# A change to a kernel

A Trainium2 kernel in raw Bass. Each change is traced through the code before it is run; then its result is given, and at the end why.

## The inputs

From the reference program:

~~~python
kernel_name = 'mk_xattn_seq_d4_seqx_r8_3a2d96'
~~~

The reference program's inputs, by name, type and shape:

~~~text
x: float32 [8, 100, 128]
ctx_1024: float32 [8, 1444, 128]
mask_Bx1xSxS2_bf0: bool [8, 1, 100, 1444]
L0_xattn_wq: float32 [128, 128]
L0_xattn_wk: float32 [128, 128]
L0_xattn_wv: float32 [128, 128]
L0_xattn_wo: float32 [128, 128]
L0_xattn_bo: float32 [128]
L0_xattn_gq: float32 [128]
L0_xattn_gkv: float32 [128]
L1_xattn_Wq: float32 [128, 128]
L1_xattn_bq: float32 [128]
L1_xattn_Wk: float32 [128, 128]
L1_xattn_bk: float32 [128]
L1_xattn_Wv: float32 [128, 128]
L1_xattn_bv: float32 [128]
L1_xattn_Wo: float32 [128, 128]
L1_xattn_bo: float32 [128]
L1_xattn_gamma: float32 [128]
L1_xattn_beta: float32 [128]
L2_xattn_Wq: float32 [128, 128]
L2_xattn_bq: float32 [128]
L2_xattn_Wk: float32 [128, 128]
L2_xattn_bk: float32 [128]
L2_xattn_Wv: float32 [128, 128]
L2_xattn_bv: float32 [128]
L2_xattn_W1: float32 [512, 128]
L2_xattn_b1: float32 [512]
L2_xattn_W2: float32 [128, 512]
L2_xattn_b2: float32 [128]
L2_xattn_ln_g: float32 [128]
L2_xattn_ln_b: float32 [128]
L3_xattn_Wq: float32 [128, 128]
L3_xattn_bq: float32 [128]
L3_xattn_Wk: float32 [128, 128]
L3_xattn_bk: float32 [128]
L3_xattn_Wv: float32 [128, 128]
L3_xattn_bv: float32 [128]
L3_xattn_ln_gamma: float32 [128]
L3_xattn_ln_beta: float32 [128]
~~~

## The kernel

This version passes the check below. Parts that the changes do not touch are left out, as marked.

~~~python
from contextlib import ExitStack
import numpy as np
import concourse.bass as bass
from concourse import mybir
F32 = mybir.dt.float32
F16 = mybir.dt.float16
BF16 = mybir.dt.bfloat16
U8 = mybir.dt.uint8
I32 = mybir.dt.int32
ALU = mybir.AluOpType
ACT = mybir.ActivationFunctionType
AX = mybir.AxisListType.X
B, S, D = 8, 100, 128
KEYS = 1444
H, DH = 16, 8
T, HT = 4, 4
QW = HT * S
FF = 512
NCH = 12
LONG = KEYS - (KEYS // NCH) * NCH
ROWS = [KEYS // NCH + (c < LONG) for c in range(NCH)]
COL = [sum(ROWS[:c]) for c in range(NCH + 1)]
SPANS = [(0, 4, ROWS[0]), (4, NCH, ROWS[4])]
GROUPS = [range(0, 4), range(4, 8), range(8, 12)]
SCALE = float(DH) ** -0.5
# ... lines 26 to 32 stand in the diff
TWO_ONES = float(np.ones(2, np.float16).view(np.float32)[0])
ROW = {n: i for i, n in enumerate(
    ["gq", "bo0", "bv1", "bo1", "g1", "b1", "bv2", "g2", "b2", "ff2", "bv3", "g3", "b3"])}
COLC = {n: i for i, n in enumerate(["gkv", "bk1", "bk2", "bk3", "bq2", "ffb0", "ffb1", "ffb2", "ffb3"])}
NG = [3, 3, 0, 3]
STEPS = [T * NCH, T * NCH, 0, T * NCH]
EPS = [1e-6, 1e-5, 1e-5, 1e-6]
NSTEP = NCH * T
AT = {"ct0": 0, "ct1": 3, "ct2": 6, "O": 7, "k0": 9, "OT": 11, "k1": 12, "wo": 14, "k2": 15, "xT": 17, "q": 19,
      "v0": 22, "v1": 24, "v2": 26, "mk0": 28, "mk1": 30, "mk2": 32, "mt0": 36, "mt1": 37, "mn": 41}
# ... lines 43 to 55 stand in the diff
    def __init__(self, layer, batch):
        self.L, self.batch = layer, batch
        self.par = batch % 2
        self.third = (B * (layer if layer < 2 else 2) + batch) % 3
    def rows_of(self, tile):
        return tile[:, self.batch, :]
def build(nc, ctx_in, x_in, mask_in, w_qkv, w_o, w_1, w_2, rows_in, cols_in, bq_in, headmask_in, heads_in, ident_in,
          causal_in, out):
    with ExitStack() as es:
        def sb(name, shape, dt=F32):
            return es.enter_context(nc.sbuf_tensor(name, shape, dt))
        def psum(name, banks=1):
            return es.enter_context(nc.psum_tensor(name, [128, 512 * banks], F32))
        wq = sb("wq", [128, 4, T, PARTS])
        wk = sb("wk", [128, 4, D])
        wv = sb("wv", [128, 4, D])
        wo = sb("wo", [128, 2, D])
        w1 = sb("w1", [128, FF])
        w2 = sb("w2", [128, FF // 128, D])
        wq16 = sb("wq16", [128, 2, 4, T, PARTS], F16)
        wk16 = sb("wk16", [128, 2, 4, D], F16)
        wv16 = sb("wv16", [128, 2, 4, D], F16)
        rows = sb("rows", [S, len(ROW), D])
        cols = sb("cols", [128, len(COLC)])
        bq = sb("bq", [PARTS, 4, T])
        bqs = sb("bqs", [PARTS, 4, T])
        headmask = sb("headmask", [PARTS, 3])
        headmask16 = sb("headmask16", [PARTS, 2], F16)
        ident = sb("ident", [128, 128])
        ident16 = sb("ident16", [128, 128], F16)
# ... lines 86 to 88 left out
        heads = sb("heads", [128, H])
        bq2 = sb("bq2", [128, 1])
# ... lines 91 to 94 left out
        maskflag = sb("maskflag", [1, 1], I32)
# ... lines 96 to 100 left out
        maskmax = sb("maskmax", [128, 2, NCH, S], BF16)
# ... lines 102 to 106 left out
        ctf = sb("ctf", [128, KEYS])
        ct = sb("ct", [128, 2, 2, KEYS], F16)
        kf = sb("kf", [128, KEYS])
        kp = sb("kp", [128, 2, KEYS], F16)
        krep = sb("krep", [PARTS, 2, T, KEYS], F16)
        vx = sb("vx", [128, 2, NCH * PAIRS, VW])
        xcur = sb("xcur", [S, D])
        xT = sb("xT", [128, 2, S], F16)
        qf = sb("qf", [PARTS, T, S])
        qs = sb("qs", [PARTS, T, S], F16)
        qx = sb("qx", [PARTS, 3, T, 2, S], F16)
        mx = sb("mx", [128, 2, T * QW], F16)
        mneg = sb("mneg", [S, H], F16)
        mrow = sb("mrow", [H, S], F16)
        probs = sb("probs", [128, PR, QW])
        osb = sb("osb", [128, QW])
        osum = sb("osum", [S, 2, H])
        oatt = sb("oatt", [S, 2, D])
        oT = sb("oT", [128, S])
# ... lines 126 to 133 left out
        cx2 = sb("cx2", [128, 2, S])
        k2 = sb("k2", [128, S])
        q2 = sb("q2", [128, S])
        v2 = sb("v2", [S, H, DH + 1])
        kbd2 = sb("kbd2", [128, H, S])
        sc2 = sb("sc2", [S, H, S])
        max2 = sb("max2", [S, H])
        pT2 = sb("pT2", [S, H, S])
        att2 = sb("att2", [S, D])
        aT2 = sb("aT2", [128, S])
        hT = sb("hT", [128, FF // 128, S])
        outsb = sb("outsb", [S, D])
        kept = nc.dram_tensor("kept", (2, 128, 2, KEYS), F16, kind="Internal").ap()
# ... lines 147 to 153 stand in the diff
            "ctx_loaded": [32, 32, 0, 32], "row_power": [1, 0, 0, 0], "ctx_normal": [1, 0, 0, 0],
            "ct_filled": G, "ct_read": G, "ct_lo": G, "k_filled": G, "k_read": G, "k_lo": G,
            "x_copied": one, "xT_filled": one, "x_hi": one, "x_lo": one, "q_filled": one, "q_read": one,
            "q_parts": one, "q_spread": one, "v_filled": G, "v_ready": G,
# ... lines 158 to 160 left out
            "m_ready": [2, 2, 0, 2], "mn_filled": one, "mrow_ready": one, "mrow_in": [32, 32, 0, 32],
            "sexp_ready": STEPS, "probs_ready": STEPS, "pv_done": STEPS,
            "acc_copied": one, "o_filled": one, "o_read": one, "o_normal": [0, 1, 0, 0], "oT_filled": no2,
            "oT_ready": no2, "wo_filled": no2, "wo_read": no2,
# ... lines 165 to 172 left out
        for name, per in {"nat2_in": 32, "cx2_filled": 1, "cx2_read": 1, "kqv2_filled": 1, "kqv2_read": 1,
                          "kbd2_ready": 1, "s2_filled": 4, "s2_read": 4, "max2_ready": 1, "less2_ready": 1,
                          "exp2_ready": 1, "pt2_filled": 4, "pt2_read": 4, "o2_filled": 1, "o2_read": 1,
                          "var2_ready": 1, "rstd2_ready": 1, "att2_ready": 1, "at2_filled": 1, "at2_read": 1,
                          "h2_filled": 1, "h2_read": 4, "w2_filled": 1, "w2_read": 1, "x2_next": 1, "own_2": 7}.items():
            PER[name] = [0, 0, per, 0]
        setup_names = ["const_in", "pool_ready", "ones_ready", "acc_zero", "wk_ready", "x_ready", "rest_ready", "x_power", "x_root", "setup",
                       "mask_in_all", "mask_counted", "flag_filled", "flag_ready"]
        sem = {name: es.enter_context(nc.semaphore(name)) for name in list(PER) + setup_names}
        READ = {"xT": ("x_lo", 1), "q": ("q_read", 1), "mn": ("mrow_ready", 1), "O": ("o_read", 1),
                "mt0": ("m_ready", 1), "mt1": ("m_ready", 2), "OT": ("oT_ready", 1), "wo": ("wo_read", 1), "cx2": ("cx2_read", 1), "kqv2": ("kqv2_read", 1),
                "o2": ("o2_read", 1), "at2": ("at2_read", 1), "h2": ("h2_read", 4), "w2": ("w2_read", 1)}
        for t in range(T):
            READ[f"s2{t}"] = ("s2_read", t + 1)
            READ[f"pt2{t}"] = ("pt2_read", t + 1)
        for g in range(3):
            READ[f"ct{g}"] = ("ct_read", g + 1)
            READ[f"k{g}"] = ("k_read", g + 1)
            READ[f"v{g}"] = ("v_ready", g + 1)
            READ[f"mk{g}"] = ("mask_ready", g + 1)
# ... lines 193 to 200 left out
        def max_tile(s, j):
            u, i = (s.top, j + LEAD) if j + LEAD < NSTEP else (s.prep, j + LEAD - NSTEP)
            return (u, i) if u is not None else None
        class Stage:
            def __init__(self, load=None, prep=None, top=None, exp=None, post=None):
                self.load, self.prep, self.top, self.exp, self.post = load, prep, top, exp, post
                self.att2, self.ff2 = [Unit(2, u.batch) if u is not None and u.L == 3 else None
# ... lines 208 to 211 left out
            return Stage(unit(n + 3), unit(n + 2), unit(n + 1), unit(n), unit(n - 1))
        def pipeline(units, run, first=-3, last=None):
            n = first
            last = len(units) if last is None else last
# ... lines 216 to 224 stand in the diff
                if use == "flag":
                    pe.wait_ge(sem["flag_ready"], 1)
                else:
                    pe.wait_ge(*at(READ[use][0], u, READ[use][1]))
# ... lines 229 to 233 left out
        def _(sp):
# ... lines 235 to 239 left out
            def load(u):
                src = batch_of(ctx_in, u)
# ... lines 242 to 244 left out
                sp.dma_start(nat[0:full, :, :], src[0:full * NCH * D].rearrange("(p c d) -> p c d", c=NCH, d=D)
                             ).then_inc(sem["ctx_loaded"], 16)
                sp.dma_start(nat[full:full + 1, 0:LONG, :], src[full * NCH * D:KEYS * D].rearrange("(b c d) -> b c d", b=1, d=D)
                             ).then_inc(sem["ctx_loaded"], 16)
            def load2(u):
                src = batch_of(ctx_in, u)
# ... lines 251 to 254 left out
                sp.dma_start(nat2[:, :], src[0:S * D].rearrange("(s d) -> s d", d=D)).then_inc(sem["nat2_in"], 16)
            def keep_keys(u, g):
                _, c0, n, _ = groups()[g]
                sp.wait_ge(*at("k_lo", u, g + 1))
                sp.wait_ge(*at(f"krep_in{g}", u, PER[f"krep_in{g}"][u.L] * -1))
                sp.dma_start(kept[u.par, :, :, c0:c0 + n], kp[:, :, c0:c0 + n]).then_inc(sem[f"k_kept{g}"], 16)
            def replicate(u, g, before, steps):
                _, c0, n, _ = groups()[g]
# ... lines 263 to 267 left out
                for i in range(2):
                    for j, part in enumerate((0, 0, 1)):
# ... lines 270 to 281 left out
            def maximum_row(u):
                sp.wait_ge(*at("mrow_ready", u, 1))
                for i in range(2):
                    at_row = STRIP * i + KROWS
                    sp.dma_start(qx[at_row:at_row + 1, u.third, :, :, :].rearrange("o t f s -> o (t f) s"),
                                 mrow[H // 2 * i:H // 2 * i + H // 2, :]).then_inc(sem["mrow_in"], 16)
            def store(u):
                dst = batch_of(out, u)
# ... lines 290 to 293 left out
            def stage(s, n):
# ... lines 295 to 300 left out
                if s.prep is not None and s.prep.L == 1:
                    src = batch_of(mask_in, s.prep)
# ... lines 303 to 318 left out
            def load_constants():
                for dst, src in ((ident[:, :], ident_in[0]), (xall[:, :, :], x_in.rearrange("b s d -> s b d")),
# ... lines 321 to 328 left out
                    sp.dma_start(dst, src).then_inc(sem["const_in"], 16)
# ... lines 330 to 338 left out
        def _(pool):
            def low_part(u, g, src, dst, reads, done):
                _, c0, n, _ = groups()[g]
# ... lines 342 to 357 left out
            def spread(u, before):
                if before is not None:
                    pool.wait_ge(*at("sexp_ready", before, NSTEP))
# ... lines 361 to 366 left out
            def squares(u):
                pool.wait_ge(*at("ctx_loaded", u, 32))
                for c0, c1, r in SPANS:
                    last = pool.tensor_tensor(sq[0:r, c0:c1, :], nat[0:r, c0:c1, :], nat[0:r, c0:c1, :], ALU.mult)
                last.then_inc(sem["squares_ready"], 1)
            def normalise(u):
                pool.wait_ge(*at("row_power", u, 1))
                for c0, c1, r in SPANS:
                    last = pool.tensor_tensor(rinv[0:r, c0:c1], ssq[0:r, c0:c1], half[0:r, c0:c1], ALU.pow)
                last.then_inc(sem["own_rinv"], 1)
                pool.wait_ge(*at("own_rinv", u, 1))
                for c0, c1, r in SPANS:
                    last = pool.tensor_tensor(nat[0:r, c0:c1, :], nat[0:r, c0:c1, :],
                                              rinv[0:r, c0:c1].unsqueeze(2).broadcast_to([r, c1 - c0, D]), ALU.mult)
                last.then_inc(sem["ctx_normal"], 1)
            def stage(s, n):
                if s.prep is not None:
                    for g in range(3):
                        low_part(s.prep, g, ctf, ct[:, s.prep.par], "ct_read", "ct_lo")
                if s.att2 is not None:
                    spread2(s.att2)
                if s.prep is not None:
                    for g in range(3):
                        low_part(s.prep, g, kf, kp, "k_read", "k_lo")
# ... lines 391 to 403 left out
            for i in range(2):
                pool.memset(vx[:, i, :, :], 0.0).then_inc(sem["pool_ready"], 1)
                pool.wait_ge(sem["pool_ready"], 2 + 2 * i)
                pool.memset(vx[:, i, :, :].rearrange("p a (f e) -> p a f e", f=2)[:, :, :, DH:DH + 1], 1.0
                            ).then_inc(sem["pool_ready"], 1)
                pool.wait_ge(sem["pool_ready"], 3 + 2 * i)
            pool.memset(v2[:, :, DH:DH + 1], 1.0).then_inc(sem["pool_ready"], 1)
            pool.wait_ge(sem["x_power"], 1)
            pool.tensor_tensor(rinvx[:, :], ssqx[:, :], half[0:S, 0:B], ALU.pow).then_inc(sem["x_root"], 1)
            pipeline(UNITS, stage, first=-2)
# ... lines 414 to 422 stand in the diff
                               at("ctx_loaded", u, PER["ctx_loaded"][u.L]))
                ps = begin(f"ct{g}", u)
                chunks, c0, _, r = groups()[g]
                for c in chunks:
                    to = chunk(c)[0] - c0
                    last = pe.transpose(ps[:, to:to + r], nat[0:r, c, :], ident[0:r, 0:r])
                last.then_inc(sem["ct_filled"], 1)
            def keys(u, g):
# ... lines 431 to 434 left out
                _, c0, n, _ = groups()[g]
                for j, (w, c) in enumerate(((0, 0), (0, 1), (1, 0))):
                    last = pe.matmul(ps[:, 0:n], wk16[:, w, u.L, :], ct[:, u.par, c, c0:c0 + n], start=(j == 0),
                                     stop=(j == 2))
                last.then_inc(sem["k_filled"], 1)
            def vals(u, g):
# ... lines 441 to 443 left out
                for i, c in enumerate(groups()[g][0]):
                    c0, r = chunk(c)
                    for j, (w, p) in enumerate(((0, 0), (1, 0), (0, 1))):
                        last = pe.matmul(ps[0:r, D * i:D * i + D], ct[:, u.par, p, c0:c0 + r], wv16[:, w, u.L, :],
                                         start=(j == 0), stop=(j == 2))
                last.then_inc(sem["v_filled"], 1)
            def mask(u, g):
                if g == 0:
                    pe.wait_ge(*at("mask_copied", u, 1))
                ps = begin(f"mk{g}", u)
# ... lines 454 to 457 left out
            def inputs(u):
                pe.wait_ge(*at("x_copied", u, 1))
                ps = begin("xT", u)
                pe.transpose(ps[:, 0:S], xcur[:, :], ident[0:S, 0:S]).then_inc(sem["xT_filled"], 1)
            def queries(u):
                pe.wait_ge(*at("x_lo", u, 1))
                ps = begin("q", u)
                for t in range(T):
                    for j, (w, p) in enumerate(((0, 0), (0, 1), (1, 0))):
                        last = pe.matmul(ps[0:PARTS, S * t:S * t + S], wq16[:, w, u.L, t, :], xT[:, p, :],
# ... lines 468 to 473 left out
            def max_product(u, j, a, masks):
                c, tp, i = tile_of(j)
                c0, r = chunk(c)
                if a == 0:
# ... lines 478 to 483 left out
                    pe.wait_ge(*at("smax_used", u, j - MR + 1))
# ... lines 485 to 493 left out
            def maxima(u, i):
                n = chunk(0)[1]
                pe.wait_ge(*at("smax_used", u, NSTEP))
# ... lines 497 to 508 left out
            def exp_product(u, j, a, masks):
                c, tp, i = tile_of(j)
                c0, r = chunk(c)
                if a == 0:
# ... lines 513 to 516 left out
                    pe.wait_ge(*at("probs_ready", u, j - SR + 1))
# ... lines 518 to 526 left out
                    last.then_inc(sem["sexp_ready"], 1)
            def values(u, j):
# ... lines 529 to 535 left out
                if VALUES_AT[j] >= NSTEP and j % TOGETHER == 0:
                    pe.wait_ge(*at("probs_ready", u, j + TOGETHER))
                for a in range(2):
                    q = 2 * a + i
                    last = pe.matmul(acc[32 * q:32 * q + VW, 2 * S * tp:2 * S * tp + 2 * S],
                                     vx[0:r, u.par, PAIRS * c + 2 * (2 * tp + a) + i, :],
                                     probs[0:r, j % PR, 2 * S * a:2 * S * a + 2 * S],
                                     start=(c == 0 and tp == 0), stop=(c == NCH - 1), skip_group_check=True)
                last.then_inc(sem["pv_done"], 1)
            def output(u):
                pe.wait_ge(*at("acc_copied", u, 1))
                ps = begin("O", u)
# ... lines 548 to 550 left out
            def output_back(u):
                pe.wait_ge(*at("o_normal" if u.L else "o_read", u, 1))
                ps = begin("OT", u)
                pe.transpose(ps[:, 0:S], oatt[:, 0, :], ident[0:S, 0:S]).then_inc(sem["oT_filled"], 1)
            def project(u):
                pe.wait_ge(*at("oT_ready", u, 1))
                ps = begin("wo", u)
                pe.matmul(ps[0:S, 0:D], oT[:, :], wo[:, u.L, :], start=True, stop=True).then_inc(sem["wo_filled"], 1)
            def context_input2(u):
                pe.wait_ge(*at("nat2_in", u, 32))
                ps = begin("cx2", u)
                pe.transpose(ps[:, 0:S], nat2[:, :], ident[0:S, 0:S])
                pe.transpose(ps[:, S:2 * S], x2[:, :], ident[0:S, 0:S]).then_inc(sem["cx2_filled"], 1)
            def keys_queries_values2(u):
                pe.wait_ge(*at("cx2_read", u, 1))
                ps = begin("kqv2", u)
                pe.matmul(ps[:, 0:S], wk[:, 2, :], cx2[:, 0, :], start=True, stop=True)
                for t in range(T):
                    pe.matmul(ps[32 * t:32 * t + 32, S:2 * S], wq[:, 2, t, 0:32], cx2[:, 1, :], start=True, stop=True)
                pe.matmul(ps[0:S, 2 * S:2 * S + D], cx2[:, 0, :], wv[:, 2, :], start=True, stop=True
                          ).then_inc(sem["kqv2_filled"], 1)
            def scores2(u, t):
                if t == 0:
                    pe.wait_ge(*at("kbd2_ready", u, 1))
                ps = begin(f"s2{t}", u)
                pe.matmul(ps[0:S, 0:QW], q2[:, :], kbd2[:, HT * t:HT * t + HT, :].rearrange("p h s -> p (h s)"),
                          start=True, stop=True).then_inc(sem["s2_filled"], 1)
            def transposed2(u, t):
                if t == 0:
                    pe.wait_ge(*at("exp2_ready", u, 1))
                ps = begin(f"pt2{t}", u)
                for h in range(HT):
                    last = pe.transpose(ps[0:S, S * h:S * h + S], sc2[:, HT * t + h, :], ident[0:S, 0:S])
                last.then_inc(sem["pt2_filled"], 1)
            def values2(u, t):
# ... lines 586 to 592 stand in the diff
                if t == T - 1:
                    last.then_inc(sem["o2_filled"], 1)
            def attention_back2(u):
                pe.wait_ge(*at("att2_ready", u, 1))
                ps = begin("at2", u)
                pe.transpose(ps[:, 0:S], att2[:, :], ident[0:S, 0:S]).then_inc(sem["at2_filled"], 1)
            def hidden2(u):
                pe.wait_ge(*at("at2_read", u, 1))
                ps = begin("h2", u)
                for j in range(FF // 128):
                    last = pe.matmul(ps[:, S * j:S * j + S], w1[:, 128 * j:128 * j + 128], aT2[:, :], start=True, stop=True)
                last.then_inc(sem["h2_filled"], 1)
            def feed_forward2(u):
                pe.wait_ge(*at("h2_read", u, FF // 128))
                ps = begin("w2", u)
                for j in range(FF // 128):
                    last = pe.matmul(ps[0:S, 0:D], hT[:, j, :], w2[:, j, :], start=(j == 0), stop=(j == FF // 128 - 1))
                last.then_inc(sem["w2_filled"], 1)
            def layer2(s, j):
# ... lines 612 to 624 left out
                if s.ff2 is not None:
                    if j == AT2_FF["at"]:
                        attention_back2(s.ff2)
                    if j == AT2_FF["h"]:
                        hidden2(s.ff2)
                    if j == AT2_FF["w2"]:
                        feed_forward2(s.ff2)
            def flag_sum():
                pe.wait_ge(sem["mask_counted"], 1)
                ps = begin("flag", None)
                pe.matmul(ps[0:1, 0:1], maskcount[:, :], ones[:, :], start=True, stop=True
                          ).then_inc(sem["flag_filled"], 1)
            def stage(s, n, masks=False):
                for j in range(NSTEP):
# ... lines 639 to 644 left out
                    for i in range(NSTEP):
                        if VALUES_AT[i] == NSTEP + j and s.post is not None:
                            values(s.post, i)
                    for i in range(NSTEP):
                        if VALUES_AT[i] == j and s.exp is not None:
                            values(s.exp, i)
                    for g in range(3):
                        if s.prep is not None and j == AT[f"ct{g}"]:
# ... lines 653 to 655 left out
                        if s.prep is not None and s.prep.L == 1 and j == AT[f"mk{g}"]:
# ... lines 657 to 659 left out
                    if s.post is not None and j == AT["O"]:
                        output(s.post)
                    if s.post is not None and s.post.L < 3 and j == AT["OT"]:
                        output_back(s.post)
                    if s.post is not None and s.post.L < 3 and j == AT["wo"]:
                        project(s.post)
                    if s.prep is not None and j == AT["xT"]:
# ... lines 667 to 669 left out
                    for i in range(2):
                        if s.top is not None and j == AT[f"mt{i}"]:
                            maxima(s.top, i)
                    if s.top is not None and j == AT["mn"]:
                        maximum_rows(s.top)
                    layer2(s, j)
                    if n == FLAG_STAGE and j == NSTEP - 1:
# ... lines 677 to 679 left out
            flag = pe.value_load(maskflag[0:1, 0:1])
            before = list(held)
            with pe.If(flag != 0):
                pipeline(UNITS, lambda s, n: stage(s, n, masks=True), *MASK_STAGES)
            held[:] = before
# ... lines 685 to 691 stand in the diff
                _, c0, n, _ = groups()[g]
                if part == 0:
# ... lines 694 to 700 stand in the diff
            def keys(u, g, part):
                _, c0, n, _ = groups()[g]
                if part == 0:
                    if g == 0:
# ... lines 705 to 711 stand in the diff
                    op.then_inc(sem["k_read"], 1)
            def vals(u, g):
                chunks, _, _, r = groups()[g]
                if u is UNITS[0]:
                    act.wait_ge(sem["pool_ready"], 6)
# ... lines 717 to 723 stand in the diff
                act.copy(maskb[:, :], mask8[:, :]).then_inc(sem["mask_copied"], 1)
# ... lines 725 to 731 stand in the diff
                    act.wait_ge(sem["x_ready"], 1)
                if u.L:
                    act.wait_ge(*(at("x_next", Unit(0, u.batch), 1) if u.L == 1 else
                                  at("x2_next", Unit(2, u.batch), 1)))
                act.copy(xcur[:, :], u.rows_of(xall)
# ... lines 737 to 747 stand in the diff
                act.wait_ge(*at("sexp_ready", u, j + 1))
                act.activation(probs[0:r, j % PR, :], sexp[j % SR][0:r, 0:QW], ACT.Exp).then_inc(sem["probs_ready"], 1)
            def accumulated(u):
                act.wait_ge(*at("pv_done", u, STEPS[u.L]))
# ... lines 752 to 769 stand in the diff
                        act.activation(sc2[:, :, :], sc2[:, :, :], ACT.Exp).then_inc(sem["exp2_ready"], 1)
# ... lines 771 to 788 stand in the diff
                    if s.exp is not None:
                        exps(s.exp, j)
                    if s.post is not None and j == ACC_AT:
                        accumulated(s.post)
                    for g in range(3):
                        for part in range(2):
                            if s.prep is not None and j == AT[f"ct{g}"] + part:
                                context(s.prep, g, part)
                            if s.prep is not None and j == AT[f"k{g}"] + part:
                                keys(s.prep, g, part)
                        if s.prep is not None and s.prep.L == 1 and j == AT[f"mk{g}"]:
# ... lines 800 to 802 left out
                    if s.post is not None and s.post.L < 3 and j == AT["OT"]:
                        output_back(s.post)
                    if s.prep is not None and j == AT["xT"] - 3:
                        input_copy(s.prep)
                    if s.prep is not None and j == AT["xT"]:
                        inputs(s.prep)
                    if s.prep is not None and s.prep.L == 1 and j == AT["mk0"] - 3:
                        mask_bytes(s.prep)
                    layer2(s, j)
                    if n == FLAG_STAGE - 1 and j == AT["v2"] + 1:
                        act.wait_ge(sem["mask_in_all"], 16)
                        act.activation(anymask[:, :], anymask[:, :], ACT.Copy, accum_out=maskcount[:, :]
                                       ).then_inc(sem["mask_counted"], 1)
                    if s.top is not None and j == AT["mn"]:
# ... lines 817 to 823 stand in the diff
        def _(dve):
            counted = {}
            def own(name, u, op):
# ... lines 827 to 830 left out
            def power(u, part):
                if part == 0:
                    dve.wait_ge(*at("squares_ready", u, 1))
                c0, c1, r = SPANS[part]
                op = dve.tensor_reduce(ssq[0:r, c0:c1], sq[0:r, c0:c1, :], AX, ALU.add)
                if part == 1:
                    own("own_power", u, op)
                    for c0, c1, r in SPANS:
                        op = dve.tensor_scalar(ssq[0:r, c0:c1], ssq[0:r, c0:c1], 1.0 / D, EPS[0], ALU.mult, ALU.add)
# ... lines 840 to 849 stand in the diff
                dve.wait_ge(*at("q_spread", u, 0))
                own("own_q", u, dve.tensor_copy(qs[:, :, :], qf[:, :, :]))
                dve.scalar_tensor_tensor(out=qs[:, :, :], in0=qs[:, :, :], scalar=headmask[:, 2:3], in1=qf[:, :, :],
                                         op0=ALU.mult, op1=ALU.add).then_inc(sem["q_parts"], 1)
            def maximum(u, i):
# ... lines 855 to 857 left out
                src, dst = smax[i % MR][0:r, 0:QW], mx[0:r, u.par, QW * t:QW * t + QW]
                if c == 0:
                    op = dve.tensor_copy(dst, src)
                else:
                    op = dve.tensor_tensor(dst, src, dst, ALU.max)
# ... lines 863 to 869 stand in the diff
                own(own_name, u, dve.tensor_reduce(mv[:, k, 0:1], src, AX, ALU.add))
                own(own_name, u, dve.scalar_tensor_tensor(out=xn[:, k, :], in0=mv[:, k, 0:1].broadcast_to([S, D]),
                                                          scalar=-1.0 / D, in1=src, op0=ALU.mult, op1=ALU.add))
                own(own_name, u, dve.tensor_tensor_reduce(squared[:, k, :], xn[:, k, :], xn[:, k, :], 1.0, 0.0, ALU.mult,
                                                          ALU.add, mv[:, k, 1:2]))
                dve.tensor_scalar(vare[:, k:k + 1], mv[:, k, 1:2], 1.0 / D, EPS[u.L], ALU.mult, ALU.add
                                  ).then_inc(sem[done], 1)
            def scale(u, dst, done):
                k, own_name, ready = (1, "own_2", "rstd2_ready") if u.L == 2 else (0, "own_ln", "rstd_ready")
                dve.wait_ge(*at(ready, u, 1))
                own(own_name, u, dve.scalar_tensor_tensor(out=xn[:, k, :], in0=xn[:, k, :], scalar=rstd[:, k:k + 1],
                                                          in1=rows[:, ROW[f"g{u.L}"], :], op0=ALU.mult, op1=ALU.mult))
                dve.tensor_tensor(dst, xn[:, k, :], rows[:, ROW[f"b{u.L}"], :], ALU.add).then_inc(sem[done], 1)
            def residual(u):
# ... lines 884 to 890 stand in the diff
                    op = dve.reciprocal(sums[:, f], o[:, f, :, :, (DH + 1) * f + DH])
                own("own_o", u, op)
                for f in range(2):
                    op = dve.tensor_tensor(to[:, f], o[:, f, :, :, (DH + 1) * f:(DH + 1) * f + DH],
                                           sums[:, f].unsqueeze(3).broadcast_to([S, 2, 4, DH]), ALU.mult)
# ... lines 896 to 899 left out
                bv = rows[:, ROW[f"bv{u.L}"], :]
                if u.L == 1:
                    dve.tensor_tensor(oatt[:, 0, :], oatt[:, 0, :], bv, ALU.add).then_inc(sem["o_normal"], 1)
                    return
                own("own_o", u, dve.tensor_tensor(y[:, 0, :], oatt[:, 0, :], bv, ALU.add))
                own("own_o", u, dve.tensor_tensor(y[:, 0, :], y[:, 0, :], residual(u), ALU.add))
# ... lines 906 to 912 stand in the diff
                    dve.tensor_tensor(residual(u), y[:, 0, :], residual(u), ALU.add).then_inc(sem["x_next"], 1)
                    return
                own("own_y", u, dve.tensor_tensor(y[:, 0, :], y[:, 0, :], residual(u), ALU.add))
# ... lines 916 to 926 stand in the diff
                dve.wait_ge(*at("o2_read", u, 1))
                own("own_2", u, dve.tensor_tensor(y[:, 1, :], oatt[:, 1, :], rows[:, ROW["bv2"], :], ALU.add))
                own("own_2", u, dve.tensor_tensor(y[:, 1, :], y[:, 1, :], residual(u), ALU.add))
# ... lines 930 to 936 stand in the diff
            def layer2(s, j):
                if s.att2 is not None:
                    for t in range(T):
                        if j == AT2[f"s{t}"]:
                            causal2(s.att2, t)
                    if j == AT2["max"]:
                        dve.wait_ge(*at("s2_read", s.att2, T))
                        dve.tensor_reduce(max2[:, :], sc2[:, :, :], AX, ALU.max, negate=True).then_inc(sem["max2_ready"], 1)
                    if j == AT2["o"] + 1:
                        output2(s.att2)
                    if j == AT2["scale"]:
                        scale(s.att2, att2[:, :], "att2_ready")
                if s.ff2 is not None and j == AT2_FF["w2"] + 1:
                    feed_forward2(s.ff2)
            def stage(s, n):
                counted.clear()
                for j in range(NSTEP):
# ... lines 954 to 956 left out
                    if s.post is not None and j == AT["O"] + 1:
                        output(s.post)
                    if s.post is not None and s.post.L < 3 and j == AT["wo"] + 1:
                        projected(s.post)
                    if s.prep is not None and j == AT["xT"]:
# ... lines 962 to 964 left out
                    if s.post is not None and s.post.L == 1 and j == AT["q"] + 3:
                        scale(s.post, residual(s.post), "x_next")
                    if s.post is not None and s.post.L == 3 and j == AT["q"] + 3:
                        dve.wait_ge(*at("out_sent", s.post, 0))
                        scale(s.post, outsb[:, :], "out_ready")
                    for part in range(2):
                        if s.load is not None and s.load.L == 0 and j == AT["v2"] + 3 + 3 * part:
                            power(s.load, part)
                    for i in range(2):
                        if s.top is not None and j == AT[f"mt{i}"]:
# ... lines 975 to 994 left out
            dve.tensor_scalar(ssqx[:, :], ssqx[:, :], 1.0 / D, EPS[0], ALU.mult, ALU.add).then_inc(sem["x_power"], 1)
# ... lines 996 to 1008 left out
            dve.tensor_scalar(bq2[:, :], cols[:, COLC["bq2"]:COLC["bq2"] + 1], SCALE, None, ALU.mult)
            dve.memset(ones[:, :], 1.0).then_inc(sem["rest_ready"], 1)
            pipeline(UNITS, stage, first=-2)
def kernel(**inputs):
# ... lines 1013 to 1028 left out
    rows = np.stack([a[row[n]] for n in ROW])
    b1 = a["L2_xattn_b1"].reshape(FF // 128, 128)
    cols = np.stack([a["L0_xattn_gkv"], a["L1_xattn_bk"], a["L2_xattn_bk"], a["L3_xattn_bk"], a["L2_xattn_bq"],
# ... lines 1032 to 1057 left out
~~~

## The check

Each version is built for the chip and then run in the instruction-level simulator with its race detector on. The run must end, and the outputs must be finite and agree with the reference within bounds. A version can fail by a data race, a semaphore race, a deadlock, NaN or inf, wrong values, a read of memory that it has not written, or a refusal by the build. The simulator fills memory that was never written with NaN and refuses most reads of bytes that still belong to an earlier tile.

## Change 1, to the kernel above

~~~diff
--- before.py
+++ after.py
@@ -26,7 +26,7 @@
 MASKED = [-30000.0, -1e30]
 VW = 2 * (DH + 1)
 PAIRS = H // 2
-PR, SR, MR = 10, 2, 3
+PR, SR, MR = 10, 3, 3
 PARTS = 128
 STRIP = 64
 KROWS = 48
@@ -43,13 +43,8 @@
 AT2 = {"cx": 4, "kqv": 10, "s0": 16, "s1": 18, "s2": 20, "s3": 21, "max": 22, "exp": 28, "pt0": 30, "pt1": 32,
        "pt2": 34, "pt3": 36, "o": 40, "scale": 45}
 AT2_FF = {"at": 1, "h": 8, "w2": 13}
-BANK = {"ct0": 0, "ct1": 1, "ct2": 0, "O": 1, "k0": 0, "OT": 1, "k1": 0, "wo": 1, "k2": 0, "xT": 1, "q": 0, "v0": 1,
-        "v1": 0, "v2": 1, "mk0": 0, "mk1": 1, "mk2": 0, "mt0": 1, "mt1": 0, "mn": 1, "flag": 1}
-BANK3 = {"ct0": 0, "at2": 1, "ct1": 0, "cx2": 1, "ct2": 0, "O": 1, "h2": 0, "k0": 1, "kqv2": 0, "k1": 1, "w2": 0, "k2": 1,
-         "s20": 0, "xT": 1, "s21": 0, "q": 1, "s22": 0, "s23": 1, "v0": 0, "v1": 1, "v2": 0, "pt20": 1, "pt21": 0,
-         "pt22": 1, "pt23": 0, "mt0": 1, "mt1": 0, "o2": 1, "mn": 0}
 TOGETHER = 4
-VALUES_AT = [j // TOGETHER * TOGETHER + TOGETHER + 1 for j in range(NSTEP)]
+VALUES_AT = [j // TOGETHER * TOGETHER + TOGETHER + SR - 1 for j in range(NSTEP)]
 LEAD = 13
 ACC_AT = 3
 class Unit:
@@ -147,7 +142,7 @@
         smax = [psum(f"smax{i}") for i in range(MR)]
         sexp = [psum(f"sexp{i}") for i in range(SR)]
         acc = psum("acc")
-        shared = [psum(f"shared{i}") for i in range(2)]
+        shared = psum("shared")
         G = NG
         one, no2 = [1, 1, 0, 1], [1, 1, 0, 0]
         PER = {
@@ -216,9 +211,7 @@
             while n <= last:
                 run(stage_of(n, units), n)
                 n += 1
-        def bank(use, u):
-            return BANK3[use] if u is not None and u.L >= 2 else BANK[use]
-        held = [None, None]
+        held = [None]
         def await_read(pe, i):
             if held[i] is not None:
                 use, u = held[i]
@@ -414,9 +407,9 @@
         @block.tensor
         def _(pe):
             def begin(use, u):
-                await_read(pe, bank(use, u))
-                held[bank(use, u)] = (use, u)
-                return shared[bank(use, u)]
+                await_read(pe, 0)
+                held[0] = (use, u)
+                return shared
             def context(u, g):
                 if g == 0:
                     pe.wait_ge(*at("ctx_normal", u, 1) if u.L == 0 else
@@ -586,7 +579,7 @@
                 if t == 0:
                     pe.wait_ge(*at("pt2_read", u, T))
                     begin("o2", u)
-                ps = shared[bank("o2", u)]
+                ps = shared
                 for h in range(HT * t, HT * t + HT):
                     last = pe.matmul(ps[0:S, (DH + 1) * h:(DH + 1) * h + DH + 1], pT2[:, h, :], v2[:, h, :], start=True,
                                      stop=True)
@@ -685,7 +678,7 @@
             with pe.Else():
                 pipeline(UNITS, stage, *MASK_STAGES)
             pipeline(UNITS, stage, first=MASK_STAGES[1] + 1)
-            held[:] = [None, None]
+            held[:] = [None]
         @block.scalar
         def _(act):
             def context(u, g, part):
@@ -694,7 +687,7 @@
                     act.wait_ge(*at("ct_filled", u, g + 1))
                     if g == 0:
                         act.wait_ge(*at("ct_lo", u, 0))
-                dst, src = (ctf[:, c0:c0 + n], ct[:, u.par, 0, c0:c0 + n])[part], shared[bank(f"ct{g}", u)][:, 0:n]
+                dst, src = (ctf[:, c0:c0 + n], ct[:, u.par, 0, c0:c0 + n])[part], shared[:, 0:n]
                 op = act.copy(dst, src) if u.L else act.mul(dst, src, cols[:, COLC["gkv"]:COLC["gkv"] + 1])
                 if part == 1:
                     op.then_inc(sem["ct_read"], 1)
@@ -705,7 +698,7 @@
                         for i in range(3):
                             act.wait_ge(*at(f"k_kept{i}", u, 0))
                     act.wait_ge(*at("k_filled", u, g + 1))
-                dst, src = (kf[:, c0:c0 + n], kp[:, 0, c0:c0 + n])[part], shared[bank(f"k{g}", u)][:, 0:n]
+                dst, src = (kf[:, c0:c0 + n], kp[:, 0, c0:c0 + n])[part], shared[:, 0:n]
                 bk = COLC[f"bk{u.L}"] if u.L else 0
                 op = act.activation(dst, src, ACT.Identity, bias=cols[:, bk:bk + 1]) if u.L else act.copy(dst, src)
                 if part == 1:
@@ -717,7 +710,7 @@
                 act.wait_ge(*at("v_filled", u, g + 1))
                 a0, a1 = PAIRS * chunks[0], PAIRS * (chunks[-1] + 1)
                 act.copy(vx[0:r, u.par, a0:a1, :].rearrange("p a (f e) -> p a f e", f=2)[:, :, :, 0:DH],
-                         shared[bank(f"v{g}", u)][0:r, 0:2 * DH * (a1 - a0)].rearrange("p (a f d) -> p a f d", f=2, d=DH)
+                         shared[0:r, 0:2 * DH * (a1 - a0)].rearrange("p (a f d) -> p a f d", f=2, d=DH)
                          ).then_inc(sem["v_ready"], 1)
             def mask_bytes(u):
                 act.wait_ge(*at("mask_loaded", u, 16))
@@ -725,7 +718,7 @@
             def mask(u, g):
                 c0, r = GROUPS[g][0], ROWS[GROUPS[g][0]]
                 act.wait_ge(*at("mk_filled", u, g + 1))
-                act.copy(maskmax[0:r, u.par, c0:c0 + 4, :], shared[bank(f"mk{g}", u)][0:r, :].bitcast(BF16)[:, 0:4 * S].rearrange(
+                act.copy(maskmax[0:r, u.par, c0:c0 + 4, :], shared[0:r, :].bitcast(BF16)[:, 0:4 * S].rearrange(
                     "p (c s) -> p c s", c=4)).then_inc(sem["mask_ready"], 1)
             def input_copy(u):
                 if u is UNITS[0]:
@@ -737,11 +730,11 @@
                          ).then_inc(sem["x_copied"], 1)
             def inputs(u):
                 act.wait_ge(*at("xT_filled", u, 1))
-                act.copy(xT[:, 0, :], shared[bank("xT", u)][:, 0:S]).then_inc(sem["x_hi"], 1)
+                act.copy(xT[:, 0, :], shared[:, 0:S]).then_inc(sem["x_hi"], 1)
             def maximum_rows(u):
                 act.wait_ge(*at("mn_filled", u, 1))
                 act.wait_ge(*at("mrow_in", u, 0))
-                act.copy(mrow[:, :], shared[bank("mn", u)][0:H, :].bitcast(F16)[:, 0:S]).then_inc(sem["mrow_ready"], 1)
+                act.copy(mrow[:, :], shared[0:H, :].bitcast(F16)[:, 0:S]).then_inc(sem["mrow_ready"], 1)
             def exps(u, j):
                 r = chunk(j // T)[1]
                 act.wait_ge(*at("pv_done", u, j - PR + 1))
@@ -752,18 +745,18 @@
                 act.copy(osb[:, :], acc[:, 0:QW]).then_inc(sem["acc_copied"], 1)
             def output_back(u):
                 act.wait_ge(*at("oT_filled", u, 1))
-                act.copy(oT[:, :], shared[bank("OT", u)][:, 0:S]).then_inc(sem["oT_ready"], 1)
+                act.copy(oT[:, :], shared[:, 0:S]).then_inc(sem["oT_ready"], 1)
             def layer2(s, j):
                 u = s.att2
                 if u is not None:
                     if j == AT2["cx"]:
                         act.wait_ge(*at("cx2_filled", u, 1))
-                        act.copy(cx2[:, :, :].rearrange("p a s -> p (a s)"), shared[bank("cx2", u)][:, 0:2 * S]).then_inc(sem["cx2_read"], 1)
+                        act.copy(cx2[:, :, :].rearrange("p a s -> p (a s)"), shared[:, 0:2 * S]).then_inc(sem["cx2_read"], 1)
                     if j == AT2["kqv"]:
                         act.wait_ge(*at("kqv2_filled", u, 1))
-                        act.activation(k2[:, :], shared[bank("kqv2", u)][:, 0:S], ACT.Identity, bias=cols[:, COLC["bk2"]:COLC["bk2"] + 1])
-                        act.activation(q2[:, :], shared[bank("kqv2", u)][:, S:2 * S], ACT.Identity, bias=bq2[:, :], scale=SCALE)
-                        act.copy(v2[:, :, 0:DH], shared[bank("kqv2", u)][0:S, 2 * S:2 * S + D].rearrange("s (h d) -> s h d", d=DH)
+                        act.activation(k2[:, :], shared[:, 0:S], ACT.Identity, bias=cols[:, COLC["bk2"]:COLC["bk2"] + 1])
+                        act.activation(q2[:, :], shared[:, S:2 * S], ACT.Identity, bias=bq2[:, :], scale=SCALE)
+                        act.copy(v2[:, :, 0:DH], shared[0:S, 2 * S:2 * S + D].rearrange("s (h d) -> s h d", d=DH)
                                  ).then_inc(sem["kqv2_read"], 1)
                     if j == AT2["exp"]:
                         act.wait_ge(*at("less2_ready", u, 1))
@@ -771,18 +764,18 @@
                     for t in range(T):
                         if j == AT2[f"pt{t}"]:
                             act.wait_ge(*at("pt2_filled", u, t + 1))
-                            act.copy(pT2[:, HT * t:HT * t + HT, :].rearrange("p h s -> p (h s)"), shared[bank(f"pt2{t}", u)][0:S, 0:QW]
+                            act.copy(pT2[:, HT * t:HT * t + HT, :].rearrange("p h s -> p (h s)"), shared[0:S, 0:QW]
                                      ).then_inc(sem["pt2_read"], 1)
                 u = s.ff2
                 if u is not None:
                     if j == AT2_FF["at"]:
                         act.wait_ge(*at("at2_filled", u, 1))
-                        act.copy(aT2[:, :], shared[bank("at2", u)][:, 0:S]).then_inc(sem["at2_read"], 1)
+                        act.copy(aT2[:, :], shared[:, 0:S]).then_inc(sem["at2_read"], 1)
                     if j == AT2_FF["h"]:
                         act.wait_ge(*at("h2_filled", u, 1))
                         for i in range(FF // 128):
                             k = COLC["ffb0"] + i
-                            act.activation(hT[:, i, :], shared[bank("h2", u)][:, S * i:S * i + S], ACT.Gelu, bias=cols[:, k:k + 1]
+                            act.activation(hT[:, i, :], shared[:, S * i:S * i + S], ACT.Gelu, bias=cols[:, k:k + 1]
                                            ).then_inc(sem["h2_read"], 1)
             def stage(s, n):
                 for j in range(NSTEP):
@@ -817,7 +810,7 @@
                         maximum_rows(s.top)
                     if n == FLAG_STAGE and j == NSTEP - 1:
                         act.wait_ge(sem["flag_filled"], 1)
-                        act.copy(maskflag[:, :], shared[BANK["flag"]][0:1, 0:1]).then_inc(sem["flag_ready"], 1)
+                        act.copy(maskflag[:, :], shared[0:1, 0:1]).then_inc(sem["flag_ready"], 1)
             act.wait_ge(sem["const_in"], 16 * 14)
             pipeline(UNITS, stage)
         @block.vector
@@ -840,10 +833,10 @@
                     op.then_inc(sem["row_power"], 1)
             def inputs(u):
                 dve.wait_ge(*at("x_hi", u, 1))
-                dve.tensor_tensor(xT[:, 1, :], shared[bank("xT", u)][:, 0:S], xT[:, 0, :], ALU.subtract).then_inc(sem["x_lo"], 1)
+                dve.tensor_tensor(xT[:, 1, :], shared[:, 0:S], xT[:, 0, :], ALU.subtract).then_inc(sem["x_lo"], 1)
             def queries(u):
                 dve.wait_ge(*at("q_filled", u, 1))
-                dve.scalar_tensor_tensor(out=qf[:, :, :], in0=shared[bank("q", u)][0:PARTS, 0:T * S].rearrange("p (t s) -> p t s", t=T),
+                dve.scalar_tensor_tensor(out=qf[:, :, :], in0=shared[0:PARTS, 0:T * S].rearrange("p (t s) -> p t s", t=T),
                                          scalar=SCALE, in1=bqs[:, u.L, :].unsqueeze(2).broadcast_to([PARTS, T, S]),
                                          op0=ALU.mult, op1=ALU.add).then_inc(sem["q_read"], 1)
                 dve.wait_ge(*at("q_read", u, 1))
@@ -863,7 +856,7 @@
                 op.then_inc(sem["smax_used"], 1)
             def maxima(u, i):
                 dve.wait_ge(*at("mt_filled", u, i + 1))
-                dve.tensor_reduce(mneg[:, 8 * i:8 * i + 8], shared[bank(f"mt{i}", u)][0:S, :].bitcast(F16).rearrange(
+                dve.tensor_reduce(mneg[:, 8 * i:8 * i + 8], shared[0:S, :].bitcast(F16).rearrange(
                     "s (h n) -> s h n", h=8)[:, :, 0:chunk(0)[1]], AX, ALU.max, negate=True).then_inc(sem["m_ready"], 1)
             def centre(u, src):
                 k, own_name, done = (1, "own_2", "var2_ready") if u.L == 2 else (0, "own_ln", "var_ready")
@@ -884,7 +877,7 @@
                 return u.rows_of(xall)
             def output(u):
                 dve.wait_ge(*at("o_filled", u, 1))
-                o = shared[bank("O", u)][0:S, :].rearrange("s (a f q v) -> s f a q v", a=2, f=2, q=4)
+                o = shared[0:S, :].rearrange("s (a f q v) -> s f a q v", a=2, f=2, q=4)
                 sums = osum[:, 0, :].rearrange("s (a q f) -> s f a q", a=2, q=4)
                 to = oatt[:, 0, :].rearrange("s (a q f d) -> s f a q d", a=2, q=4, f=2)
                 for f in range(2):
@@ -906,7 +899,7 @@
                 centre(u, y[:, 0, :])
             def projected(u):
                 dve.wait_ge(*at("wo_filled", u, 1))
-                dve.tensor_tensor(y[:, 0, :], shared[bank("wo", u)][0:S, 0:D], rows[:, ROW[f"bo{u.L}"], :], ALU.add
+                dve.tensor_tensor(y[:, 0, :], shared[0:S, 0:D], rows[:, ROW[f"bo{u.L}"], :], ALU.add
                                   ).then_inc(sem["wo_read"], 1)
                 dve.wait_ge(*at("wo_read", u, 1))
                 if u.L == 0:
@@ -916,11 +909,11 @@
                 centre(u, y[:, 0, :])
             def causal2(u, t):
                 dve.wait_ge(*at("s2_filled", u, t + 1))
-                dve.tensor_tensor(sc2[:, HT * t:HT * t + HT, :], shared[bank(f"s2{t}", u)][0:S, 0:QW].rearrange("p (h s) -> p h s", h=HT),
+                dve.tensor_tensor(sc2[:, HT * t:HT * t + HT, :], shared[0:S, 0:QW].rearrange("p (h s) -> p h s", h=HT),
                                   causal[:, :].unsqueeze(1).broadcast_to([S, HT, S]), ALU.add).then_inc(sem["s2_read"], 1)
             def output2(u):
                 dve.wait_ge(*at("o2_filled", u, 1))
-                o = shared[bank("o2", u)][0:S, 0:(DH + 1) * H].rearrange("s (h e) -> s h e", h=H)
+                o = shared[0:S, 0:(DH + 1) * H].rearrange("s (h e) -> s h e", h=H)
                 own("own_2", u, dve.reciprocal(osum[:, 1, :].unsqueeze(2), o[:, :, DH:DH + 1]))
                 dve.tensor_tensor(oatt[:, 1, :].rearrange("s (h d) -> s h d", h=H), o[:, :, 0:DH],
                                   osum[:, 1, :].unsqueeze(2).broadcast_to([S, H, DH]), ALU.mult).then_inc(sem["o2_read"], 1)
@@ -930,7 +923,7 @@
                 centre(u, y[:, 1, :])
             def feed_forward2(u):
                 dve.wait_ge(*at("w2_filled", u, 1))
-                dve.tensor_tensor(y[:, 1, :], shared[bank("w2", u)][0:S, 0:D], rows[:, ROW["ff2"], :], ALU.add
+                dve.tensor_tensor(y[:, 1, :], shared[0:S, 0:D], rows[:, ROW["ff2"], :], ALU.add
                                   ).then_inc(sem["w2_read"], 1)
                 dve.wait_ge(*at("w2_read", u, 1))
                 dve.tensor_tensor(residual(u), y[:, 1, :], att2[:, :], ALU.add).then_inc(sem["x2_next"], 1)
~~~

### Trace

1. Hunks in order.
- `SR` goes 2 to 3: the `sexp` ring and every use of `SR`.
- `BANK` and `BANK3` are deleted. `VALUES_AT` offset becomes `TOGETHER + SR - 1`, so 4+2 instead of 4+1.
- `shared` becomes one PSUM tensor; `sexp` has three.
- `bank()` is deleted; `held` has one entry.
- `begin` always uses entry 0 and returns `shared`; `values2` takes `ps = shared`.
- `held[:]` is reset to one None.
- ScalarE readers (ct, k, v, mk, xT, mn, OT, cx2, kqv2, pt2, at2, h2, flag) read `shared`.
- VectorE readers (xT, q, mt, O, wo, s2, o2, w2) read `shared`.

2. PSUM space: `smax` 3, `sexp` 3, `acc` 1, `shared` 1, which is 8 banks. Before it was 3+2+1+2, also 8. Each tensor is 512 fp32, one bank exactly, so this fits.

3. Leftover names. Every printed use of `bank(`, `BANK` or `shared[i]` is in a hunk. `shared[0:S, :]` and the bitcasts keep the former tile shape. `before = list(held)` and its restore work on a one-entry list.

4. `sexp` ring. PE product j writes slot j%3, last used by j-3. The line `pe.wait_ge(*at("probs_ready", u, j - SR + 1))` asks for j-2 exponentials, which is tile j-3 finished. For j=0 the target is two below the previous unit's total, so its tile 45 is done, and slot 0 held 45. NSTEP is 48 and 48%3=0, so slots continue over units.

5. Do values still find their probabilities? Tiles 4k..4k+3 are now issued at step 4k+6.
- k=0: step 6; product 6 waits for `probs_ready` 4. Tiles 0..3 are finished.
- k=5: step 26; product 26 waits for 24, and tiles 20..23 are finished.
- k=10: step 46; it waits for 44, tiles 40..43.
- k=11: step 50, which is step 2 of the next stage. Here `VALUES_AT[j] >= NSTEP and j % TOGETHER == 0` waits for 44+4=48.

The product calls stand in left-out lines ahead of the values loop, so the wait precedes the matmuls on PE.

6. Does the `probs` ring of 10 survive later values? `exps` j waits for `pv_done` j-9. Tile 9 needs 0; tile 10 needs 1, issued at step 6; tile 12 needs 3, also step 6. Tile 14 needs 5, issued at step 10. PE product j needs exponential j-3, which needs pv tile j-13, issued no later than step j-7. No cycle arises.

At a unit change 48%10=8, so new tile 0 takes the slot of old tile 40, while the count wait only reaches 39. New tile 0 also waits for `sexp_ready`, raised by a PE matmul after old step 46, where 40..43 were issued. The Trainium skill's TensorE page has matmuls complete in program order. New tile 4 takes old 44's slot: its `sexp_ready` comes at step 4, after the values of step 2. Both close.

7. Accumulator. The last old values are at step 2, and ScalarE's `accumulated` at step 3 waits for all 48. It runs after `exps` 3, which needs only PE step 3. Output on PE at 7 waits for `acc_copied`. New values first write at step 6, formerly 5; any wait for the copy there is left out, and the move only widens the distance.

8. One shared bank: data safety. Each `begin` waits for the READ semaphore of the use directly before it. xT is released by `x_lo`, raised by VectorE after ScalarE's `x_hi`, so both reads are finished. mt0 is released by `m_ready` 1, mt1 by 2, h2 by all four increments. The ct and k reads are released by part 1, the second read on the same in-order ScalarE queue. No two engines are in the bank together.

9. One shared bank: can it deadlock? A `begin` at PE step j may wait on a reader at step j or earlier, provided the reader needs only products of step j, which PE issued already.
- ct0 at 0, ScalarE reads at 0 and 1; at2 at 1, from `layer2` at the step's end. ScalarE does context part 1 before its at2 wait.
- ct1 3, cx2 4: part 1 of ct1 at ScalarE 4 precedes cx2 there.
- ct2 6, O 7: ct2's part 1 is at ScalarE 7, after `exps` 7, whose product PE issued first.
- O read on VectorE at 8; h2 at PE 8 waits for it, and output does not need h2.
- k0 9, kqv2 10: keys part 1 comes before kqv2 on ScalarE.
- OT 11, k1 12, w2 13: k1's part 1 is at 13.
- wo 14 waits for w2's VectorE read at 14; projected is at 15, so not ahead of it. k2 at 15 waits for that.
- s20 16 after k2's part 1 at 16; xT 17 after `causal2` 16; s21 18 after `x_lo` 17; q 19 after `causal2` 18.

10. q to s22 is tight. s22 at PE 20 now waits for `q_read`; with both in `BANK3` it was formerly in the other bank. VectorE `causal2(2)` at 20 waits for s22. If `queries` runs at VectorE 19 or 20 it is ahead of `layer2` and there is no cycle; at 21 it would be one. That call's step is left out (lines 962 to 964), next to `inputs` at `AT["xT"]`. Nothing printed puts it at 21.

11. Later: s23 21 after `causal2` 20; v0 22 after 21. v0, v1, v2 are two steps apart, mk likewise, with mask reads in the same step. pt20..pt22 are read by ScalarE in their own step. At 36, PE does mt0 and then pt23: pt23 waits for VectorE maxima at 36, which needs only mt0. mt1 at 37 waits for ScalarE's pt23 copy at 36.

12. o2 holds the bank over several `values2` calls. Could another `begin` fall between? The call steps are left out. With the last at 40 (VectorE reads at `AT2["o"] + 1` = 41) and four calls, the first is 37, after mt1 because `layer2` ends the step; 38 to 40 contain no `begin`. All four at 40 works too. mn at 41 waits for `o2_read` at VectorE 41, which does not depend on mn. ScalarE's mn copy at 41 frees the bank for the next ct0. The flag use at step 47 is released by `flag_ready`.

13. Start flags: every shared use opens with start matmuls or transposes and runs its groups one at a time, after the preceding use has been read, so clearing bits harms no open group.

14. Weighing: bank count, both rings and values timing close on printed lines. The riskiest access is the s22 write to the single bank behind q, closed by `begin`'s `await_read` on `q_read`; its freedom from deadlock rests on a left-out step number, as does the spread of o2. A hang is the main remaining risk, and the forecast is a pass.

Verdict before the run: it passes the check (chance of passing: 77 in 100).

### Result

The version passed the check. It also gave the right result on a Trainium2 chip.

## Why change 1 passed

A near version failed with a data race:

~~~text
RaceCondition: Single-core race (core 0)
READ(probs) without proper synchronization with prior op WRITE(probs) which is Activation instruction #39, but this READ is only synchronized with Activation instructions through #38.
Prior Instruction I-21073 : ACT Activation wait:S[sexp_ready]>=4 out=[dt.float32@probs_set+1200:[[4000, 121], [1, 400]]] in=[dt.float32@sexp0_set:[[512, 121], [1, 400]], 0, 1, 0] func=ActivationFunctionType.Exp  update:S[probs_ready]++1
[cut]
~~~

From that version to this one:

~~~diff
--- before.py
+++ after.py
@@ -45,5 +45,5 @@
 AT2_FF = {"at": 1, "h": 8, "w2": 13}
 TOGETHER = 4
-VALUES_AT = [j // TOGETHER * TOGETHER + TOGETHER + 1 for j in range(NSTEP)]
+VALUES_AT = [j // TOGETHER * TOGETHER + TOGETHER + SR - 1 for j in range(NSTEP)]
 LEAD = 13
 ACC_AT = 3
~~~

The easiest place to break was the wait that the values matmuls share with the score products. For most groups `values` has no wait of its own on `probs_ready`. The printed explicit wait needs `VALUES_AT[j] >= NSTEP`, true only for tiles 44..47. The other groups rely on the product of the same PE step, which waits for `j - SR + 1`.

With `SR` at 3, that wait at step 5 covers three exponentials, tiles 0..2. The near version, with offset `TOGETHER + 1`, reads tiles 0..3 at step 5, so tile 3 is unordered.

The message fits. The prior ACT write has `wait:S[sexp_ready]>=4`, reads `sexp0_set` (3 % 3 = 0) and writes `probs_set+1200`, slot 3 of 400 each. The read is synchronised through #38 while the write is #39, one short. The reader is not named; it is likely the `values` matmul for tile 3.

`TOGETHER + SR - 1` moves the group to step 6, where the wait is 6 - 3 + 1 = 4. In general step 4k+6 waits for 4k+4, exactly the last tile read. The deciding rule is from the code: the group's step minus `SR` plus one must reach the group's end. With `SR` at 2 the old offset gave 5 - 2 + 1 = 4, which protected the kernel before.

The trace in hindsight. Step 5 decided it: groups at 4k+6 find waits of 4, 24 and 44, and the last group has its own wait for 48. Step 6 closed the `probs` ring at the unit change through PE's in-order completion, as the skill's TensorE page states. 

Steps 7, 10, 11 and 12 rested partly on left-out lines: the wait before the new accumulator write, the step of VectorE `queries`, the steps of the v reads, and the calls of `values2`. Step 12's start at 37 was a guess. The pass settles that the single shared bank neither hangs nor races on the path that ran; it does not show where those calls stand.

To carry over. When a ring depth such as `SR` changes, recompute every wait of the form `j - SR + 1` and check each later reader on that engine that relies on it for its data, here the grouped `values` reads.
